# A change to a kernel

A Trainium2 kernel in raw Bass for eight cores. Each change is traced through the code before it is run; then its result is given, and at the end why.

## The inputs

From the reference program:

~~~python
kernel_name = 'mk_recurrent_d1_jaxref_1024_852f9b'
~~~

The reference program's inputs, by name, type and shape, before any split over the cores:

~~~text
L0_attn_x: float32 [8, 4096, 1024]
L0_attn_ln_gamma: float32 [1024]
L0_attn_ln_beta: float32 [1024]
L0_attn_in_proj_w: float32 [1024, 4096]
L0_attn_conv_w: float32 [2048, 1, 4]
L0_attn_conv_b: float32 [2048]
L0_attn_x_proj_w: float32 [2048, 32]
L0_attn_dt_proj_w: float32 [2048, 2048]
L0_attn_dt_proj_b: float32 [2048]
L0_attn_A_log: float32 [2048, 16]
L0_attn_D_param: float32 [2048]
L0_attn_out_proj_w: float32 [2048, 1024]
L0_ffn_weight: float32 [1024, 1024]
L0_ffn_aux_weight1: float32 [1024, 1024]
L0_ffn_aux_weight2: float32 [1024, 1024]
L0_ffn_bias: float32 [1024]
~~~

## The kernel

This version passes the check below. Parts that the changes do not touch are left out, as marked.

~~~python
import numpy as np
import ml_dtypes
from contextlib import ExitStack
import concourse.bass as bass
import concourse.mybir as mybir
from concourse.bass_utils import run_bass_kernel_spmd
F32 = mybir.dt.float32
BF16 = mybir.dt.bfloat16
AF = mybir.ActivationFunctionType
ALU = mybir.AluOpType
D, DI, S, T = 1024, 2048, 16, 4096
NJ, NK = DI // 128, D // 128
TS = 1024
HT = TS // 2
NCH = T // TS
NQ = NCH * NJ
NT = T // 128
TT = TS // 128
EPS = 1e-5
CLAMP = 20.0
P_CB, P_DTB, P_GAM, P_BET, P_D = 0, 16, 32, 40, 48
C_EPS, C_EPS2, C_ONE, C_CL = 0, 1, 2, 3
NW = 2 * NK * 128
LNJ = (0, 1, 3, 4, 9, 10, 12, 14)
LNT = tuple(j + 1 for j in LNJ)
LATE = ((0,) * 9 + (3, 1) + (0,) * 5,
        (0, 0, 3, 3, 1, 3, 3, 1, 0, 3, 1, 3, 3, 1, 3, 0))
MJ = (1, 2, 3, 4)
OJ = tuple(range(5, 16))
NO = len(OJ)
def items(j):
    if j < 7:
        return [j]
    if j == 7:
        return [7, 8]
    return [j + 1] if j < 15 else []
class Slot:
    def __init__(self, q):
        c, j = divmod(q, NJ)
        self.c, self.j, self.q = c, j, q
        front = c < NCH - 1
        self.its = [(c + 1) * NJ + i for i in items(j)] if front else []
        self.ln = c < NCH - 2 and j in LNJ
        self.lt = c < NCH - 2 and j in LNT
        self.n = (c + 2) * TT + LNJ.index(j) if self.ln else None
        self.nt = (c + 2) * TT + LNT.index(j) if self.lt else None
        two = len(self.its) == 2
        spill = front and j == 8
        last = front and j == NJ - 1
        b = LATE[c < NCH - 2][j] if front else 0
        self.p_d = 4 if last else 3 if spill else b - 1
        self.a_d = (self.p_d + 4, self.p_d + 6)
        k = self.p_d + 7
        self.a_sp = (k, k + 1, k + 2)
        self.v_mx = max(11, k + 3) if front else 11
        if last:
            self.p_t, self.a_xh, self.a_xn = 10, (13, 14), 15
        else:
            self.p_t, self.a_xh, self.a_xn = 4 + b, (9 + b // 2, 10 + b // 2), \
                11 + b // 2
        if self.lt:
            self.p_u, self.p_v, self.a_u = 9 + b // 2, 11 + b // 2, 12 + b // 2
            self.a_v, self.p_z, self.a_z = 15, 16, 19
        elif spill:
            self.p_u, self.p_v, self.a_u = 10, 12, 14
            self.a_v, self.p_z, self.a_z = 15, 16, 19
        elif two:
            self.p_u, self.p_v, self.a_u, self.a_v = 13, 16, 16, 20
            self.p_z = self.a_z = None
        else:
            self.p_u, self.p_v, self.a_u = 3 + b, 6 + b, 7 + b
            self.a_v = self.p_z = max(11, 10 + b)
            self.a_z = self.a_v + 4
        self.two, self.spill, self.last = two, spill, last
def z_of(q):
    s = Slot(q)
    if s.c == NCH - 1 or s.j == 0:
        return None
    if s.last:
        return (s.c + 2) * NJ - 1
    return s.its[0] - 1
def bank_order():
    for n in range(TT):
        yield "T", n
    for i in range(NJ):
        yield "u", i
        yield "z", i
        yield "v", i
        if i % 2 == 0 and i:
            yield "T", TT + i // 2 - 1
    yield "x", 0
    yield "d", 0
    yield "T", 2 * TT - 1
    for q in range(NQ):
        c, j = divmod(q, NJ)
        if c < NCH - 1 and j == NJ - 1:
            yield "x", c + 1
        if q + 1 < NQ:
            yield "d", q + 1
        if c < NCH - 2 and j in LNT:
            yield "T", (c + 2) * TT + LNT.index(j)
        if c < NCH - 1:
            its = [(c + 1) * NJ + i for i in items(j)]
            if j == 8:
                yield "z", its[0] - 1
            for i in its:
                yield "u", i
                yield "v", i
                if len(its) < 2 or i == its[0]:
                    yield "z", i
        elif j in MJ:
            for m in range(4):
                yield "m", 4 * (j - 1) + m
        elif j in OJ:
            yield "f", OJ.index(j)
            yield "s", OJ.index(j)
def bank_set(kind, n):
    if kind == "u" and n < NJ:
        return 0
    if kind == "z" and n < NJ or kind == "T" and n < 2 * TT:
        return 1
    return 2 if kind == "x" and n == 0 else 3
def number_groups():
    made, grp = [0] * 4, {}
    for key in bank_order():
        grp[key] = made[bank_set(*key)]
        made[bank_set(*key)] += 1
    return grp
GRP = number_groups()
def build_program():
    nc = bass.Bass("TRN2", target_bir_lowering=False,
                   dynamic_dma_scratch_size=1024)
    def din(name, shape, dt=F32):
        return nc.dram_tensor(name, list(shape), dt, kind="ExternalInput").ap()
    x_tm = din("x_tm", [T, D])
    win_t = din("win_t", [NJ, 128, NW])
    wdt_t = din("wdt_t", [NJ, 128, DI])
    wz_t = din("wz_t", [40, 128, D])
    xpw_t = din("xpw_t", [128, NJ * S])
    cw_t = din("cw_t", [128, 4 * NJ])
    alog_t = din("alog_t", [128, NJ * S])
    prm_t = din("prm_t", [128, 64])
    fb_t = din("fb_t", [3, D])
    msk_t = din("msk_t", [3, 3])
    idb_t = din("idb_t", [128, 128], BF16)
    out_tm = nc.dram_tensor("out_tm", [T, D], F32, kind="ExternalOutput").ap()
    def scr(name, shape, dt=BF16):
        return nc.dram_tensor(name, list(shape), dt, kind="Internal").ap()
    win_sp = scr("win_sp", [NJ, 128, NW])
# ... lines 150 to 152 left out
    fb_sp = scr("fb_sp", [3, D])
    xn_sp = scr("xn_sp", [128, NT, D])
    xh_sp = scr("xh_sp", [128, NCH, TT * D])
    sz_sp = scr("sz_sp", [128, NJ, T])
    b_sp = scr("b_sp", [NCH, S, TS])
    yb_sp = scr("yb_sp", [128, NT, NJ, 128])
    with ExitStack() as stack:
        e = stack.enter_context
        def sb(name, shape, dt=BF16):
            return e(nc.sbuf_tensor(name, list(shape), dt))
# ... lines 163 to 204 left out
        psf = e(nc.psum_tensor("psf", [128, 4096], F32))
        blk = e(nc.Block())
        def prmv(i):
            return prm[:, i:i + 1]
        def cl(i):
            return cells[:, i:i + 1]
        dab = [psf[:, i * TS:(i + 1) * TS] for i in range(2)]
        yps = psf[:, 2 * TS:3 * TS]
        def bank(p, kind, n):
            b = 2 * bank_set(kind, n) + p
            return psf[:, b * HT:(b + 1) * HT]
        def b_sem(sm, p, kind, n):
            return sm[2 * bank_set(kind, n) + p]
        x0 = brep.rearrange("p s t -> p (s t)").bitcast(F32).rearrange(
            "p (n d) -> p n d", n=TT)
# ... lines 220 to 241 left out
        xnt = brep[:, 8:12].rearrange("p s t -> p (s t)").rearrange(
            "p (n k t) -> p n k t", n=4, k=NK)
        def sem(name):
            return e(nc.semaphore(name))
        def sems(name, n=2):
            return [sem(f"{name}{i}") for i in range(n)]
        c_ld = sem("c_ld")
        v_c, g_c, a_c = sem("v_c"), sem("g_c"), sem("a_c")
        p_b, e_b = sems("p_b", 8), sems("e_b", 8)
        d_x0, d_x = sems("d_x0", TT), sems("d_x")
        v_st, a_lr, a_rr, v_nm, a_mu, a_mr, a_nm = (sem(n) for n in (
            "v_st", "a_lr", "a_rr", "v_nm", "a_mu", "a_mr", "a_nm"))
        v_bs, v_c2, g_s = sem("v_bs"), sem("v_c2"), sem("g_s")
        d_xns, d_xhs, d_xh = sems("d_xns"), sem("d_xhs"), sem("d_xh")
        d_wi, v_cw = sems("d_wi", 3), sem("v_cw")
        d_wis, d_win = sems("d_wis"), sems("d_win")
        d_wds, d_wdt = sem("d_wds"), sem("d_wdt")
        g_cd, d_cds, d_cd = sem("g_cd"), sem("d_cds"), sem("d_cd")
        d_wst, a_wz, d_wzs = sem("d_wst"), sem("a_wz"), sem("d_wzs")
        d_fbs, d_fb = sem("d_fbs"), sem("d_fb")
        a_hi, a_ho = sem("a_hi"), sem("a_ho")
        d_szs, d_sz = sems("d_szs"), sem("d_sz")
        d_bst, d_br = sems("d_bst"), sems("d_br", 4)
        a_n0 = sem("a_n0")
        a_rl, a_ex, a_ln = sem("a_rl"), sem("a_ex"), sem("a_ln")
        v_dl, a_zs = sem("v_dl"), sem("a_zs")
        g_w, g_b, a_da, v_h, a_hs = (sem(n) for n in (
            "g_w", "g_b", "a_da", "v_h", "a_hs"))
        p_y, p_ud, v_yb, d_yb = (sem(n) for n in (
            "p_y", "p_ud", "v_yb", "d_yb"))
        d_w3, d_wt, d_wo = sem("d_w3"), sems("d_wt"), sem("d_wo")
        d_ybt, d_xnt, d_xo = sems("d_ybt", 4), sems("d_xnt", 4), sems("d_xo", 4)
        d_out = sems("d_out", 4)
        d_xno, d_ybs, d_xos, d_outs = (sem(n) for n in (
            "d_xno", "d_ybs", "d_xos", "d_outs"))
        a_sis, v_ts, g_xs = sem("a_sis"), sem("v_ts"), sem("g_xs")
        p_f, a_th, a_si, p_s, v_t, g_x = (sem(n) for n in (
            "p_f", "a_th", "a_si", "p_s", "v_t", "g_x"))
        def filled(h, i, kind, n):
            h.wait_ge(b_sem(p_b, i, kind, n), GRP[kind, n] + 1)
        def read_out(h, i, kind, n):
            h.wait_ge(b_sem(e_b, i, kind, n), GRP[kind, n] + 1)
        def lnf_of(n):
            return n % 2 if n < TT else 1
        def pieces(q):
            return [p for p in (2 * (q - 28), 2 * (q - 28) + 1) if 0 <= p < 40]
        @blk.sync
        def _(h):
            for t, src in ((prm, prm_t), (cw, cw_t), (idb, idb_t),
                           (msk, msk_t), (fbx[0:3, 0:D], fb_t),
                           (wst[:, 0:NJ * S], xpw_t)):
                h.dma_start(out=t[:] if src is not fb_t else t,
                            in_=src).then_inc(c_ld, 16)
            h.dma_start(out=aneg.rearrange("p j s -> p (j s)"),
                        in_=alog_t).then_inc(c_ld, 16)
            def load_w(i):
                h.dma_start(out=wsg[i % 3], in_=win_t[i] if i < NJ else
                            wdt_t[i - NJ]).then_inc(d_wi[i % 3], 16)
            def load_x(n):
                if n >= 2 * TT + 2:
                    h.wait_ge(a_nm, n - 2 * TT - 1)
                elif n >= TT + 2:
                    h.wait_ge(v_nm, n - 1)
                h.dma_start(out=xb[:, n % 2, :], in_=x_tm[
                    n * 128:(n + 1) * 128, :]).then_inc(d_x[n % 2], 16)
            def store_ln(n):
                read_out(h, 1, "T", n)
                h.dma_start(out=xn_sp[:, n, :], in_=lnf[:, lnf_of(n)].rearrange(
                    "p k t -> p (k t)")).then_inc(d_xns[lnf_of(n)], 16)
                if n >= TT:
                    read_out(h, 0, "T", n)
                    c, t = divmod(n, TT)
                    h.dma_start(out=xh_sp[:, c, t * D:(t + 1) * D],
                                in_=lnf[:, 0].rearrange(
                                    "p k t -> p (k t)")).then_inc(d_xhs, 16)
            def load_xh(c):
                h.wait_ge(d_xhs, 16 * TT * c)
                filled(h, 1, "z", c * NJ - 1)
                h.dma_start(out=xh.rearrange("p a k t -> p (a k t)"),
                            in_=xh_sp[:, c, :]).then_inc(d_xh, 16)
            def store_sz(i):
                c, j = divmod(i, NJ)
                if i >= NJ:
                    h.wait_ge(a_zs, i - NJ + 1)
                for p in range(2):
                    if i < NJ:
                        read_out(h, p, "z", i)
                    h.dma_start(out=sz_sp[:, j, c * TS + p * HT:
                                          c * TS + (p + 1) * HT],
                                in_=szo[:, p, :]).then_inc(d_szs[p], 16)
            def load_sz(q):
                c, j = divmod(q, NJ)
                for p in range(2):
                    h.wait_ge(d_szs[p], 16 * (q + 1))
                if q:
                    h.wait_ge(v_yb, q)
                h.dma_start(out=szr[:], in_=sz_sp[
                    :, j, c * TS:(c + 1) * TS]).then_inc(d_sz, 16)
            def store_b(c):
                for p in range(2):
                    read_out(h, p, "x", c)
                    h.dma_start(out=b_sp[c, :, p * HT:(p + 1) * HT],
                                in_=bsb[:, p, :]).then_inc(d_bst[p], 16)
                for p in range(2):
                    h.wait_ge(d_bst[p], 16 * (c + 1))
            def load_b(c, g):
                if c:
                    h.wait_ge(g_b, 8 * (NJ * c - 1) + 2 * (g + 1))
                h.dma_start(
                    out=brep[:, 4 * g:4 * g + 4, :].rearrange(
                        "p s t -> p (s t)"),
                    in_=b_sp[c, 4 * g:4 * g + 4, :].rearrange(
                        "(o s) t -> o (s t)", o=1).broadcast_to(
                            [128, 4 * TS])).then_inc(d_br[g], 16)
            def load_item(i):
                filled(h, 1, "z", i - 2)
                h.wait_ge(d_wis[i % 2], 16 * 8)
                h.dma_start(out=win[:, i % 2].rearrange(
                    "p a k m -> p (a k m)"),
                    in_=win_sp[i % NJ]).then_inc(d_win[i % 2], 16)
            def load_cd(i):
                h.wait_ge(d_cds, 16 * 4)
                if i > NJ:
                    filled(h, 1, "v", i - 1)
                h.dma_start(out=cdg.rearrange("p i c -> p (i c)"),
                            in_=cd_sp[:, i % NJ, :]).then_inc(d_cd, 16)
            def store_y(q):
                c, j = divmod(q, NJ)
                h.wait_ge(v_yb, q + 1)
                h.dma_start(out=yb_sp[:, c * TT:(c + 1) * TT, j, :],
                            in_=yb.rearrange("p (n t) -> p n t", n=TT)
                            ).then_inc(d_yb, 16)
# ... lines 374 to 402 left out
            nst = 0
            def stage(src):
                nonlocal nst
                if nst:
                    h.wait_ge(a_wz, nst)
                else:
                    h.wait_ge(v_c, 1)
                h.dma_start(out=wst[:], in_=src).then_inc(d_wst, 16)
                nst += 1
            stage(wdt_t[1][:, 0:D])
            load_cd(NJ)
            store_sz(NJ - 1)
            h.wait_ge(v_cw, NJ + 1)
            h.dma_start(out=wdt_sp[0], in_=wdt.rearrange(
                "p k m -> p (k m)")).then_inc(d_wds, 16)
            store_b(0)
            for g in range(4):
                load_b(0, g)
            load_sz(0)
            stage(wdt_t[1][:, D:2 * D])
            store_ln(2 * TT - 1)
            load_xh(1)
            load_item(NJ)
            def load_os(o):
                if o == 0:
                    filled(h, 1, "m", 2 * NK - 1)
                    h.wait_ge(d_yb, 16 * (NCH - 1) * NJ)
                    for p in range(2):
                        h.wait_ge(d_szs[p], 16 * NQ)
                    h.wait_ge(a_wz, 30 + 40)
                if o >= 2:
                    filled(h, 1, "s", o - 2)
                h.dma_start(out=xns[o % 2].rearrange("p k t -> p (k t)"),
                            in_=xn_sp[:, o, :]).then_inc(d_xno, 16)
                h.dma_start(out=ybs[:, o % 2].rearrange("p j t -> p (j t)"),
                            in_=yb_sp[:, o].rearrange("p j t -> p (j t)")
                            ).then_inc(d_ybs, 16)
            def load_xos(o):
                if o:
                    h.wait_ge(d_outs, 16 * o)
                h.dma_start(out=xos[:], in_=x_tm[
                    o * 128:(o + 1) * 128, :]).then_inc(d_xos, 16)
            def store_os(o):
                h.wait_ge(g_xs, o + 1)
                h.dma_start(out=out_tm[o * 128:(o + 1) * 128, :],
                            in_=xos[:]).then_inc(d_outs, 16)
                if o + 1 < NO:
                    load_xos(o + 1)
            def store_wdt(t):
                h.wait_ge(a_wz, 2 * t)
                h.dma_start(out=wdt_sp[t], in_=wdt.rearrange(
                    "p k m -> p (k m)")).then_inc(d_wds, 16)
            def store_wz(p):
                h.wait_ge(a_wz, 30 + p + 1)
                h.dma_start(out=wz_sp[p], in_=wcb[:]).then_inc(d_wzs, 16)
            store_wdt(1)
            xnx = 2 * TT
            load_x(xnx)
            xnx += 1
            for q in range(NQ):
                s = Slot(q)
                c, j = s.c, s.j
                if q + 2 < NJ:
                    stage(wdt_t[q + 2][:, 0:D])
                if pieces(q):
                    stage(wz_t[pieces(q)[0]])
                if s.two:
                    load_item(s.its[1])
                if s.spill:
                    load_cd(s.its[0])
# ... lines 473 to 506 left out
                if s.its and s.its[-1] % NJ != NJ - 1:
                    load_item(s.its[-1] + 1)
                if c < NCH - 2 and j == NJ - 1:
                    load_xh(c + 2)
                    load_item((c + 2) * NJ)
                    load_cd((c + 2) * NJ)
                if q + 2 < NJ:
                    store_wdt(q + 2)
                if c == NCH - 1:
                    if j == 0:
                        h.wait_ge(d_wzs, 16 * 40)
                        h.wait_ge(d_xhs, 16 * (NT - TT))
                        h.wait_ge(d_xns[0], 16 * TT // 2)
                        h.wait_ge(d_xns[1], 16 * (NT - TT // 2))
                        for k in range(NK):
                            h.dma_start(out=w3[:, k, :],
                                        in_=wz_sp[k]).then_inc(d_w3, 16)
                        filled(h, 1, "v", NQ - 1)
                        filled(h, 1, "z", NQ - 1)
                        h.wait_ge(d_fbs, 16)
                        h.dma_start(out=fb3, in_=fb_sp).then_inc(d_fb, 16)
                        for m in range(2):
                            h.dma_start(out=win[:, m, 0].rearrange(
                                "p k m -> p (k m)"),
                                in_=wz_sp[NK + m]).then_inc(d_wt[m], 16)
                        h.wait_ge(p_ud, (NCH - 1) * NJ)
                        for k in range(NJ):
                            h.dma_start(out=wout[:, k, :],
                                        in_=wz_sp[24 + k]).then_inc(d_wo, 16)
                    if j in MJ:
                        for m in range(4 * (j - 1), 4 * j):
                            if m + 2 < 2 * NK:
                                filled(h, 1, "m", m)
                                h.dma_start(out=win[:, m % 2, 0].rearrange(
                                    "p k m -> p (k m)"),
                                    in_=wz_sp[NK + m + 2]).then_inc(
                                        d_wt[m % 2], 16)
                    if j in OJ:
                        load_os(OJ.index(j))
                        if j == OJ[0]:
                            load_xos(0)
                    if j - 1 in OJ:
                        store_os(OJ.index(j - 1))
            store_y(NQ - 1)
            store_os(NO - 1)
            def load_o(o):
                t = NO + o
                if o == 0:
                    h.wait_ge(g_b, 8 * NQ)
                if o >= 4:
                    h.wait_ge(p_f, 2 * (o - 3))
                    h.wait_ge(p_s, 2 * (o - 3))
                h.dma_start(out=xnt[:, o % 4].rearrange("p k t -> p (k t)"),
                            in_=xn_sp[:, t, :]).then_inc(d_xnt[o % 4], 16)
                if o == 0:
                    h.wait_ge(d_yb, 16 * (NQ - 1))
                if t == (NCH - 1) * TT:
                    h.wait_ge(d_yb, 16 * NQ)
                h.dma_start(out=ybt[:, o % 4].rearrange("p j t -> p (j t)"),
                            in_=yb_sp[:, t].rearrange("p j t -> p (j t)")
                            ).then_inc(d_ybt[o % 4], 16)
                if o == 0:
                    h.wait_ge(p_ud, NQ)
                if o >= 4:
                    h.wait_ge(d_out[o % 4], 16 * (o // 4))
                h.dma_start(out=xo[:, o % 4, :], in_=x_tm[
                    t * 128:(t + 1) * 128, :]).then_inc(d_xo[o % 4], 16)
            for o in range(2):
                load_o(o)
            for o in range(NT - NO):
                if o + 2 < NT - NO:
                    load_o(o + 2)
                h.wait_ge(g_x, o + 1)
                t = NO + o
                h.dma_start(out=out_tm[t * 128:(t + 1) * 128, :],
                            in_=xo[:, o % 4, :]).then_inc(d_out[o % 4], 16)
            for p in range(4):
                h.wait_ge(d_out[p], 16 * ((NT - NO - p + 3) // 4))
            h.wait_ge(d_outs, 16 * NO)
        @blk.vector
        def _(h):
# ... lines 588 to 596 left out
            def stats(n, src):
                for p in range(2):
                    i = h.bn_stats(bst[:, n % 2, p, :],
                                   src[:, p * HT:(p + 1) * HT])
                i.then_inc(v_bs, 1)
                h.wait_ge(v_bs, n + 1)
                h.bn_aggr(st[:, n, :], bst[:, n % 2].rearrange(
                    "p a b -> p (a b)")).then_inc(v_st, 1)
            def norm(n, src):
                h.wait_ge(a_rr, n + 1)
                h.wait_ge(v_st, n + 1)
                for p in range(2):
                    if n:
                        filled(h, p, "T", n - 1)
                    i = h.tensor_scalar(
                        ln_tm[:, p, :], src, st[:, n, 0:1],
                        rr[:, n, 1 - p:2 - p], ALU.subtract, ALU.mult)
                i.then_inc(v_nm, 1)
# ... lines 615 to 626 left out
            def cast(i):
                h.wait_ge(d_wi[i % 3], 16 * (i // 3 + 1))
                if i < NJ:
                    if i >= 2:
                        filled(h, 1, "z", i - 2)
                        h.wait_ge(d_wis[i % 2], 16 * (i // 2))
                    dst = win[:, i % 2].rearrange("p a k m -> p (a k m)")
                else:
                    dst = wdt.rearrange("p k m -> p (k m)")
                h.tensor_copy(dst, wsg[i % 3]).then_inc(v_cw, 1)
# ... lines 637 to 645 left out
                def bias_step(i):
                    nonlocal nb
                    i.then_inc(v_c2, 1)
                    nb += 1
                    h.wait_ge(v_c2, nb)
# ... lines 651 to 674 left out
            def delta(d):
                h.wait_ge(a_ln, d + 1)
                h.tensor_tensor(dl[:, d % 2, :], dl[:, d % 2, :], sp[:],
                                ALU.max).then_inc(v_dl, 1)
            def gate(q):
                h.wait_ge(p_ud, q + 1)
                h.wait_ge(p_y, S * (q + 1))
                h.wait_ge(d_sz, 16 * (q + 1))
                if q:
                    h.wait_ge(d_yb, 16 * q)
                h.tensor_tensor(yb[:], yps, szr[:], ALU.mult).then_inc(v_yb, 1)
            def product(o, p):
                filled(h, p, "s", o)
                h.wait_ge(a_sis, o + 1)
                g = gts[:, p * HT:(p + 1) * HT]
                h.tensor_tensor(g, bank(p, "s", o), g, ALU.mult).then_inc(
                    b_sem(e_b, p, "s", o), 1)
            delta(0)
            tile_xh(2 * TT - 1)
            for q in range(NQ):
                sl = Slot(q)
                c, j, n = sl.c, sl.j, sl.n
                for s in range(S):
                    m = q * S + s
                    h.wait_ge(a_da, m + 1)
                    if s % 2 == 0:
                        h.wait_ge(g_b, m // 2 + 1)
                    if m >= 8:
                        h.wait_ge(p_y, m - 7)
                        if m % 4 == 0 and m // 4 - 2 < (NCH - 1) * NJ * 4:
                            h.wait_ge(a_hs, m // 4 - 1)
                    if c and s % 4 == 0:
                        h.wait_ge(a_hs, 4 * (q - NJ) + s // 4 + 1)
                    h.tensor_tensor_scan(
                        hb[:, m % 8, :], dab[m % 2], pbf[
                            :, m // 2 % 3, s % 2, :],
                        0.0 if c == 0 else hst[:, j, s:s + 1],
                        ALU.mult, ALU.add).then_inc(v_h, 1)
                    if s == 1 and q:
                        gate(q - 1)
                    if s == 1 and sl.ln:
                        h.wait_ge(d_x[n % 2], 16 * ((n - TT) // 2 + 1))
                        stats(n, xb[:, n % 2, :])
                    if q + 1 < NQ and s == sl.v_mx:
                        delta(q + 1)
                    if c == NCH - 1 and j in OJ and s in (14, 15):
                        product(OJ.index(j), s - 14)
            gate(NQ - 1)
            for o in range(NT - NO):
                h.wait_ge(a_si, o + 1)
                for p in range(2):
                    b = 4 + 2 * (o % 2) + p
                    g = gt[:, o % 2, p * HT:(p + 1) * HT]
                    h.wait_ge(p_s, 2 * o + p + 1)
                    h.tensor_tensor(g, psf[:, b * HT:(b + 1) * HT], g,
                                    ALU.mult).then_inc(v_t, 1)
        @blk.scalar
        def _(h):
            h.wait_ge(c_ld, 16 * 7)
            an = aneg.rearrange("p j s -> p (j s)")
            h.activation(an, an, AF.Exp).then_inc(a_c, 1)
            h.wait_ge(v_c, 1)
            def roots(n):
                h.wait_ge(v_st, n + 1)
                h.activation(lr[:, n, 0:1], st[:, n, 1:2], AF.Ln,
                             bias=cl(C_EPS))
                h.activation(lr[:, n, 1:2], st[:, n, 1:2], AF.Ln,
                             bias=cl(C_EPS2), scale=1.0 + EPS).then_inc(
                                 a_lr, 1)
                h.wait_ge(a_lr, n + 1)
                h.activation(rr[:, n, :], lr[:, n, :], AF.Exp,
                             scale=-0.5).then_inc(a_rr, 1)
            def tile_xh(n, k0=0, k1=NK):
                if k0 == 0:
                    filled(h, 0, "T", n)
                if n < TT:
                    dst = xh[:, n]
                else:
                    dst = lnf[:, 0]
                    if k0 == 0:
# ... lines 755 to 762 left out
            def mean_r(n, k):
                if k == 0:
                    h.wait_ge(a_rr, n + 1)
                    h.activation(nmr[:, n, :], rr[:, n, :], AF.Identity,
                                 scale=st[:, n, 0:1]).then_inc(a_mu, 1)
                else:
                    h.wait_ge(a_mu, n - 2 * TT + 1)
                    h.activation(nmr[:, n, :], nmr[:, n, :], AF.Identity,
                                 scale=-1.0).then_inc(a_mr, 1)
            def norm(n, p):
                h.wait_ge(a_mr, n - 2 * TT + 1)
                filled(h, p, "T", n - 1)
                h.activation(ln_tm[:, p, :], xb[:, n % 2, :], AF.Identity,
                             bias=nmr[:, n, 1 - p:2 - p],
                             scale=rr[:, n, 1 - p:2 - p]).then_inc(
                                 a_nm if p else a_n0, 1)
            def tile_xn(n):
                filled(h, 1, "T", n)
                if n >= TT:
                    h.wait_ge(d_xns[1], 16 * (n - TT // 2))
                elif n >= 2:
                    h.wait_ge(d_xns[n % 2], 16 * (n // 2))
                h.activation(lnf[:, lnf_of(n)].rearrange("p k t -> p (k t)"),
                             bank(1, "T", n).bitcast(BF16), AF.Copy).then_inc(b_sem(e_b, 1, "T", n), 1)
# ... lines 787 to 805 left out
            def z_out(i):
                for p in range(2):
                    filled(h, p, "z", i)
                    if i:
                        h.wait_ge(d_szs[p], 16 * i)
                    h.activation(szo[:, p, :], bank(p, "z", i), AF.Silu).then_inc(
                        b_sem(e_b, p, "z", i), 1)
            def z_raw(i, p):
                filled(h, p, "z", i)
                if i > NJ:
                    h.wait_ge(a_zs, i - NJ)
                h.activation(zf[:, p, :], bank(p, "z", i),
                             AF.Identity).then_inc(b_sem(e_b, p, "z", i), 1)
            def z_silu(i):
                for p in range(2):
                    read_out(h, p, "z", i)
                    h.wait_ge(d_szs[p], 16 * i)
                h.activation(szo.rearrange("p a t -> p (a t)"),
                             zf.rearrange("p a t -> p (a t)"),
                             AF.Silu).then_inc(a_zs, 1)
# ... lines 826 to 835 left out
            def b_out(c, p):
                filled(h, p, "x", c)
                if c:
                    h.wait_ge(d_bst[p], 16 * c)
                h.activation(bsb[:, p, :], bank(p, "x", c)[0:S, :],
                             AF.Copy).then_inc(b_sem(e_b, p, "x", c), 1)
# ... lines 842 to 905 left out
            def keep(g):
                q, k = divmod(g, 4)
                h.wait_ge(v_h, 4 * g + 4)
                h.activation(hst[:, q % NJ, 4 * k:4 * k + 4],
                             hb[:, 4 * (g % 2):4 * (g % 2) + 4, TS - 1],
                             AF.Copy).then_inc(a_hs, 1)
            def conv_wdt(t, k):
                if k == 0:
                    filled(h, 1, "d", t - 1)
                    h.wait_ge(d_wds, 16 * t)
                h.wait_ge(d_wst, 16 * (2 * t - 1 + k))
                h.activation(wdt[:, 8 * k:8 * k + 8, :].rearrange(
                    "p k m -> p (k m)"), wst[:], AF.Copy).then_inc(a_wz, 1)
            def ffn_w_out(m):
                dst = vv if m < NK else mm
                for p in range(2):
                    filled(h, p, "m", m)
                    h.activation(dst[:, m % NK, p * HT:(p + 1) * HT],
                                 bank(p, "m", m), AF.Copy).then_inc(b_sem(e_b, p, "m", m), 1)
            def conv_wz(p):
                h.wait_ge(d_wst, 16 * (30 + p + 1))
                if p:
                    h.wait_ge(d_wzs, 16 * p)
                h.activation(wcb[:], wst[:], AF.Copy).then_inc(a_wz, 1)
            def ffn_out(o):
                if o:
                    h.wait_ge(g_xs, o)
                for p in range(2):
                    filled(h, p, "f", o)
                    h.activation(gts[:, p * HT:(p + 1) * HT],
                                 bank(p, "f", o), AF.Tanh).then_inc(
                                     b_sem(e_b, p, "f", o), 1)
                for p in range(2):
                    read_out(h, p, "f", o)
                h.activation(gts, gts, AF.Silu).then_inc(a_sis, 1)
            conv_wdt(1, 0)
            sl = None
            for q in range(NQ):
                pv, sl = sl, Slot(q)
                c, j, n, nt, its = sl.c, sl.j, sl.n, sl.nt, sl.its
                for s in range(S):
                    m = q * S + s
                    decay(q, s)
                    if m >= 5 and m % 4 == 1 and m // 4 - 1 < (
                            NCH - 1) * NJ * 4:
                        keep(m // 4 - 1)
                    if q == 0 and s == 2:
# ... lines 953 to 970 left out
                    if sl.lt and s in sl.a_xh:
                        k = sl.a_xh.index(s)
                        tile_xh(nt, 4 * k, 4 * k + 4)
                    if sl.lt and s == sl.a_xn:
# ... lines 975 to 977 left out
                    if q + 1 < NQ:
                        if s in sl.a_d:
                            dt_out(q + 1, sl.a_d.index(s))
                        if s in sl.a_sp:
                            sp_step(q + 1, sl.a_sp.index(s))
                    if sl.two:
                        i = its[0]
                        if s in (8, 9):
                            u_out(i, s - 8)
                        if s == 10:
                            v_out(i)
                            z_silu(i - 1)
                        if s in (14, 15):
                            z_raw(i, s - 14)
                    elif sl.spill and s in (11, 12):
                        z_raw(its[0] - 1, s - 11)
                    if its and s in (sl.a_u, sl.a_u + 1):
                        u_out(its[-1], s - sl.a_u)
                    if its and s == sl.a_v:
                        v_out(its[-1])
                        if z_of(q) is not None:
                            z_silu(z_of(q))
                    if its and not sl.two and s in (sl.a_z, sl.a_z + 1):
                        z_raw(its[-1], s - sl.a_z)
                    if sl.last and s == 7:
                        z_silu(z_of(q))
                    if q + 2 < NJ and s in (12, 15):
                        conv_wdt(q + 2, (s - 12) // 3)
                    if pieces(q) and s in (4, 14):
                        conv_wz(pieces(q)[(s - 4) // 10])
                    if c == NCH - 1 and j - 1 in MJ and s == 1:
                        ffn_w_out(4 * (j - 1) - 1)
                    if c == NCH - 1 and j in MJ and s in (8, 11, 14):
                        ffn_w_out(4 * (j - 1) + (s - 8) // 3)
                    if c == NCH - 1 and j in OJ and s == 11:
                        ffn_out(OJ.index(j))
            for o in range(NT - NO):
                if o >= 2:
                    h.wait_ge(g_x, o - 1)
                if o == 0:
                    h.wait_ge(p_ud, NQ)
                for p in range(2):
                    h.wait_ge(p_f, 2 * o + p + 1)
                    b = 2 * (o % 2) + p
                    h.activation(gt[:, o % 2, p * HT:(p + 1) * HT],
                                 psf[:, b * HT:(b + 1) * HT],
                                 AF.Tanh).then_inc(a_th, 1)
                h.wait_ge(a_th, 2 * (o + 1))
                h.activation(gt[:, o % 2, :], gt[:, o % 2, :],
                             AF.Silu).then_inc(a_si, 1)
        @blk.tensor
        def _(h):
            def fill(p, kind, n):
                if GRP[kind, n]:
                    h.wait_ge(b_sem(e_b, p, kind, n), GRP[kind, n])
            def tile_t(n):
                if n < 2 * TT:
                    h.wait_ge(v_nm, n + 1)
                else:
                    h.wait_ge(a_n0, n - 2 * TT + 1)
                    h.wait_ge(a_nm, n - 2 * TT + 1)
                for p in range(2):
                    fill(p, "T", n)
                    for k in range(NK):
                        i = h.transpose(bank(p, "T", n).bitcast(BF16)[:, k * 128:(k + 1) * 128],
                                        ln_tm[:, p, k * 128:(k + 1) * 128],
                                        idb[:])
                    i.then_inc(b_sem(p_b, p, "T", n), 1)
            def in_proj(kind, i, p):
                if p == 0 and kind == "u":
                    if i < NJ:
                        h.wait_ge(v_cw, i + 1)
                    else:
                        h.wait_ge(d_win[i % 2], 16 * (i // 2 - NJ // 2 + 1))
                        h.wait_ge(d_xh, 16 * (i // NJ))
                fill(p, kind, i)
                for k in range(NK):
                    x = h.matmul(bank(p, kind, i).rearrange("p (a t) -> p a t", a=4),
                                 win[:, i % 2, 0 if kind == "u" else 1, k, :],
                                 xh[:, 4 * p:4 * p + 4, k, :],
                                 start=(k == 0), stop=(k == NK - 1))
                x.then_inc(b_sem(p_b, p, kind, i), 1)
# ... lines 1060 to 1075 left out
            def x_proj(c, p):
                read_out(h, p, "v", c * NJ + NJ - 1)
                fill(p, "x", c)
                for k in range(NJ):
                    x = h.matmul(bank(p, "x", c)[0:S, :], xp3[:, k, :],
                                 uc[:, c % 2, k, p * HT:(p + 1) * HT],
                                 start=(k == 0), stop=(k == NJ - 1))
                x.then_inc(b_sem(p_b, p, "x", c), 1)
            def x_part(k):
                for p in range(2):
                    read_out(h, p, "v", k)
                    x = h.matmul(bank(p, "x", 0)[0:S, :], xp3[:, k, :],
                                 uc[:, 0, k, p * HT:(p + 1) * HT],
                                 start=(k == 0), stop=(k == NJ - 1))
                    if k == NJ - 1:
                        x.then_inc(b_sem(p_b, p, "x", 0), 1)
# ... lines 1092 to 1115 left out
                        x.then_inc(p_ud, 1)
                x.then_inc(p_y, 1)
            def y_first(q):
                c, j = divmod(q, NJ)
                if q:
                    h.wait_ge(v_yb, q)
                else:
                    for p in range(2):
                        read_out(h, p, "x", 0)
                for p in range(2):
                    h.matmul(yps[:, p * HT:(p + 1) * HT], ddg[:, j, :],
                             uc[:, c % 2, j, p * HT:(p + 1) * HT],
                             start=True, stop=False)
            def ffn_w(m):
                h.wait_ge(d_wt[m % 2], 16 * (m // 2 + 1))
                if m == 0:
                    h.wait_ge(d_w3, 16 * NK)
                for p in range(2):
                    if m == NK:
                        read_out(h, 0, "m", NK - 1)
                        read_out(h, 1, "m", NK - 1)
                    fill(p, "m", m)
                    for k in range(NK):
                        x = h.matmul(bank(p, "m", m), win[:, m % 2, 0, k, :],
                                     (w3 if m < NK else vv)[
                                         :, k, p * HT:(p + 1) * HT],
                                     start=(k == 0), stop=(k == NK - 1))
                    x.then_inc(b_sem(p_b, p, "m", m), 1)
            def ffn_tile(o):
                if o == 0:
                    h.wait_ge(d_fb, 16)
                    for p in range(2):
                        read_out(h, p, "m", 2 * NK - 1)
                h.wait_ge(d_xno, 16 * (o + 1))
                for p in range(2):
                    fill(p, "f", o)
                    for k in range(NK):
                        h.matmul(bank(p, "f", o), xns[o % 2][:, k, :],
                                 mm[:, k, p * HT:(p + 1) * HT],
                                 start=(k == 0), stop=False)
                    h.matmul(bank(p, "f", o), one3[:],
                             fb3[:, p * HT:(p + 1) * HT], start=False,
                             stop=True).then_inc(b_sem(p_b, p, "f", o), 1)
            def out_tile(o):
                if o == 0:
                    h.wait_ge(d_wo, 16 * NJ)
                h.wait_ge(d_ybs, 16 * (o + 1))
                for p in range(2):
                    fill(p, "s", o)
                    for k in range(NJ):
                        h.matmul(bank(p, "s", o), ybs[:, o % 2, k, :],
                                 wout[:, k, p * HT:(p + 1) * HT],
                                 start=(k == 0), stop=False)
                    for k in range(4):
                        x = h.matmul(
                            bank(p, "s", o)[:, k * 128:(k + 1) * 128],
                            xns[o % 2][:, 4 * p + k, :], idb[:], start=False,
                            stop=(k == 3))
                    x.then_inc(b_sem(p_b, p, "s", o), 1)
            h.wait_ge(c_ld, 16 * 7)
            h.wait_ge(v_c, 1)
            for n in range(TT):
                tile_t(n)
            for p in range(2):
                read_out(h, p, "T", TT - 1)
            for i in range(NJ):
                for kind in ("u", "z"):
                    for p in range(2):
                        in_proj(kind, i, p)
                for p in range(2):
                    conv(i, p)
                if i:
                    x_part(i - 1)
                if i % 2 == 0 and i:
                    tile_t(TT + i // 2 - 1)
            x_part(NJ - 1)
            for p in range(2):
                dt_proj(0, p)
            tile_t(2 * TT - 1)
            h.wait_ge(g_c, 1)
            sl = None
            for q in range(NQ):
# ... lines 1198 to 1202 left out
                y_first(q)
                for s in range(S):
                    y_sum(q, s)
                    if pv and pv.two and s + 16 in (pv.p_v, pv.p_v + 1):
                        conv(pv.its[1], s + 16 - pv.p_v)
                    if sl.last and s in (1, 2):
                        x_proj(c + 1, s - 1)
                    if q + 1 < NQ and sl.p_d >= 0 and s in (
                            sl.p_d, sl.p_d + 1):
                        dt_proj(q + 1, s - sl.p_d)
                    if sl.lt and s == sl.p_t:
                        tile_t(sl.nt)
                    if sl.two:
                        i = its[0]
                        if s in (4, 5):
                            in_proj("u", i, s - 4)
                        if s in (7, 8):
                            conv(i, s - 7)
                        if s == 10:
                            in_proj("z", i, 0)
                            in_proj("z", i, 1)
                    if sl.spill and s == 7:
                        in_proj("z", its[0] - 1, 0)
                        in_proj("z", its[0] - 1, 1)
                    if its and s in (sl.p_u, sl.p_u + 1):
                        in_proj("u", its[-1], s - sl.p_u)
                    if its and s in (sl.p_v, sl.p_v + 1):
                        conv(its[-1], s - sl.p_v)
                    if its and not sl.two and s == sl.p_z:
                        in_proj("z", its[-1], 0)
                        in_proj("z", its[-1], 1)
                    if c == NCH - 1 and j in MJ and s in (4, 7, 10, 13):
                        ffn_w(4 * (j - 1) + (s - 4) // 3)
                    if c == NCH - 1 and j in OJ and s == 8:
                        ffn_tile(OJ.index(j))
                    if c == NCH - 1 and j in OJ and s == 11:
                        out_tile(OJ.index(j))
                if its and not sl.two and sl.p_z == S:
                    for p in range(2):
                        in_proj("z", its[-1], p)
            h.wait_ge(d_wo, 16 * NJ)
            h.wait_ge(d_fb, 16)
            for p in range(2):
                read_out(h, p, "s", NO - 1)
            for o in range(NT - NO):
                h.wait_ge(d_xnt[o % 4], 16 * (o // 4 + 1))
                if o < 2:
                    h.wait_ge(a_da, NQ * S)
                    h.wait_ge(v_h, NQ * S)
                else:
                    h.wait_ge(a_th, 2 * (o - 1))
                for p in range(2):
                    b = 2 * (o % 2) + p
                    for k in range(NK):
                        h.matmul(psf[:, b * HT:(b + 1) * HT], xnt[:, o % 4, k],
                                 mm[:, k, p * HT:(p + 1) * HT],
                                 start=(k == 0), stop=False)
                    h.matmul(psf[:, b * HT:(b + 1) * HT], one3[:],
                             fb3[:, p * HT:(p + 1) * HT], start=False,
                             stop=True).then_inc(p_f, 1)
                h.wait_ge(d_ybt[o % 4], 16 * (o // 4 + 1))
                if o == 0:
                    h.wait_ge(v_yb, NQ)
                elif o >= 2:
                    h.wait_ge(v_t, 2 * (o - 1))
                for p in range(2):
                    b = 4 + 2 * (o % 2) + p
                    for k in range(NJ):
                        h.matmul(psf[:, b * HT:(b + 1) * HT], ybt[:, o % 4, k],
                                 wout[:, k, p * HT:(p + 1) * HT],
# ... lines 1273 to 1280 left out
        def _(h):
# ... lines 1282 to 1298 left out
            h.wait_ge(a_c, 1)
            an = aneg.rearrange("p j s -> p (j s)")
            h.tensor_scalar(an, an, -1.0, None, ALU.mult).then_inc(g_c, 1)
            def w_mul(d):
                c, j = divmod(d, NJ)
                h.wait_ge(v_dl, d + 1)
                if d >= 2:
                    h.wait_ge(g_b, 8 * (d - 1))
                if d < 2:
                    h.wait_ge(d_fbs, 16)
                h.tensor_tensor(wu[:, d % 2, :], dl[:, d % 2, :],
                                uc[:, c % 2, j, :], ALU.mult).then_inc(g_w, 1)
            def add_x(o):
                for p in range(2):
                    read_out(h, p, "s", o)
                h.wait_ge(d_xos, 16 * (o + 1))
                h.tensor_tensor(xos[:], xos[:], gts, ALU.add).then_inc(
                    g_xs, 1)
            w_mul(0)
            for q in range(NQ):
                c, j = divmod(q, NJ)
                h.wait_ge(g_w, q + 1)
                for k in range(8):
                    m = q * S + 2 * k
                    if j == 0 and k % 2 == 0:
                        h.wait_ge(d_br[k // 2], 16 * (c + 1))
                    if m >= 6:
                        h.wait_ge(v_h, m - 4)
                    h.tensor_tensor(
                        pbf[:, m // 2 % 3], wu[:, q % 2, None, :].broadcast_to(
                            [128, 2, TS]),
                        brep[:, 2 * k:2 * k + 2, :], ALU.mult).then_inc(
                            g_b, 1)
                    if c == NCH - 1 and k == 3 and j - 1 in OJ:
                        add_x(OJ.index(j - 1))
                if q + 1 < NQ:
                    w_mul(q + 1)
            add_x(NO - 1)
            for o in range(NT - NO):
                h.wait_ge(v_t, 2 * (o + 1))
                h.wait_ge(d_xo[o % 4], 16 * (o // 4 + 1))
                h.tensor_tensor(xo[:, o % 4, :], xo[:, o % 4, :],
                                gt[:, o % 2, :], ALU.add).then_inc(g_x, 1)
    return nc
_CACHE = {}
def _get_program():
    if "nc" not in _CACHE:
        _CACHE["nc"] = build_program()
    return _CACHE["nc"]
def kernel(L0_attn_x, L0_attn_ln_gamma, L0_attn_ln_beta, L0_attn_in_proj_w,
           L0_attn_conv_w, L0_attn_conv_b, L0_attn_x_proj_w, L0_attn_dt_proj_w,
           L0_attn_dt_proj_b, L0_attn_A_log, L0_attn_D_param, L0_attn_out_proj_w,
           L0_ffn_weight, L0_ffn_aux_weight1, L0_ffn_aux_weight2, L0_ffn_bias):
    f32 = np.float32
    def lay(a):
        return np.ascontiguousarray(a, dtype=f32)
    def vec_t(v, nt):
        return lay(np.asarray(v, f32).reshape(nt, 128).T)
    def tiles_t(w):
        kk, m = w.shape[0] // 128, w.shape[1] // 128
        return lay(w.reshape(kk, 128, m, 128).transpose(2, 1, 0, 3)).reshape(
            m, 128, kk * 128)
    x = np.asarray(L0_attn_x, f32)
    B = x.shape[0]
    prm = np.zeros((128, 64), f32)
    prm[:, 0:16] = vec_t(L0_attn_conv_b, NJ)
    prm[:, 16:32] = vec_t(L0_attn_dt_proj_b, NJ)
    prm[:, 32:40] = vec_t(L0_attn_ln_gamma, NK)
# ... lines 1367 to 1397 left out
    res = run_bass_kernel_spmd(nc, in_maps, core_ids=list(range(B)))
    return np.stack([np.asarray(res.results[b]["out_tm"]) for b in range(B)],
                    axis=0)
~~~

## The check

Each version is built for the chip and then run in the instruction-level simulator with its race detector on. The run must end, and the outputs must be finite and agree with the reference within bounds. A version can fail by a data race, a semaphore race, a deadlock, NaN or inf, wrong values, a read of memory that it has not written, or a refusal by the build. The simulator fills memory that was never written with NaN and refuses most reads of bytes that still belong to an earlier tile.

## Change 1, to the kernel above

~~~diff
--- before.py
+++ after.py
@@ -27,13 +27,15 @@
         (0, 0, 3, 3, 1, 3, 3, 1, 0, 3, 1, 3, 3, 1, 3, 0))
 MJ = (1, 2, 3, 4)
 OJ = tuple(range(5, 16))
-NO = len(OJ)
+NO = 2 * len(OJ)
 def items(j):
     if j < 7:
         return [j]
     if j == 7:
         return [7, 8]
     return [j + 1] if j < 15 else []
+def tiles(j):
+    return (2 * (j - OJ[0]), 2 * (j - OJ[0]) + 1) if j in OJ else ()
 class Slot:
     def __init__(self, q):
         c, j = divmod(q, NJ)
@@ -112,8 +114,9 @@
             for m in range(4):
                 yield "m", 4 * (j - 1) + m
         elif j in OJ:
-            yield "f", OJ.index(j)
-            yield "s", OJ.index(j)
+            for o in tiles(j):
+                yield "f", o
+                yield "s", o
 def bank_set(kind, n):
     if kind == "u" and n < NJ:
         return 0
@@ -272,8 +275,8 @@
         d_w3, d_wt, d_wo = sem("d_w3"), sems("d_wt"), sem("d_wo")
         d_ybt, d_xnt, d_xo = sems("d_ybt", 4), sems("d_xnt", 4), sems("d_xo", 4)
         d_out = sems("d_out", 4)
-        d_xno, d_ybs, d_xos, d_outs = (sem(n) for n in (
-            "d_xno", "d_ybs", "d_xos", "d_outs"))
+        d_xno, d_ybs = sems("d_xno"), sems("d_ybs")
+        d_xos, d_outs = sem("d_xos"), sem("d_outs")
         a_sis, v_ts, g_xs = sem("a_sis"), sem("v_ts"), sem("g_xs")
         p_f, a_th, a_si, p_s, v_t, g_x = (sem(n) for n in (
             "p_f", "a_th", "a_si", "p_s", "v_t", "g_x"))
@@ -433,10 +436,10 @@
                 if o >= 2:
                     filled(h, 1, "s", o - 2)
                 h.dma_start(out=xns[o % 2].rearrange("p k t -> p (k t)"),
-                            in_=xn_sp[:, o, :]).then_inc(d_xno, 16)
+                            in_=xn_sp[:, o, :]).then_inc(d_xno[o % 2], 16)
                 h.dma_start(out=ybs[:, o % 2].rearrange("p j t -> p (j t)"),
                             in_=yb_sp[:, o].rearrange("p j t -> p (j t)")
-                            ).then_inc(d_ybs, 16)
+                            ).then_inc(d_ybs[o % 2], 16)
             def load_xos(o):
                 if o:
                     h.wait_ge(d_outs, 16 * o)
@@ -541,12 +544,14 @@
                                     "p k m -> p (k m)"),
                                     in_=wz_sp[NK + m + 2]).then_inc(
                                         d_wt[m % 2], 16)
+                    for o in tiles(j):
+                        load_os(o)
+                    if j == OJ[0]:
+                        load_xos(0)
+                    if j - 1 in OJ:
+                        store_os(tiles(j - 1)[1])
                     if j in OJ:
-                        load_os(OJ.index(j))
-                        if j == OJ[0]:
-                            load_xos(0)
-                    if j - 1 in OJ:
-                        store_os(OJ.index(j - 1))
+                        store_os(tiles(j)[0])
             store_y(NQ - 1)
             store_os(NO - 1)
             def load_o(o):
@@ -717,8 +722,13 @@
                         stats(n, xb[:, n % 2, :])
                     if q + 1 < NQ and s == sl.v_mx:
                         delta(q + 1)
-                    if c == NCH - 1 and j in OJ and s in (14, 15):
-                        product(OJ.index(j), s - 14)
+                    if c == NCH - 1 and j in OJ and s in (9, 10):
+                        product(tiles(j)[0], s - 9)
+                    if c == NCH - 1 and j in OJ and s == 15:
+                        product(tiles(j)[1], 0)
+                    if c == NCH - 1 and j - 1 in OJ and s == 0:
+                        product(tiles(j - 1)[1], 1)
+            product(NO - 1, 1)
             gate(NQ - 1)
             for o in range(NT - NO):
                 h.wait_ge(a_si, o + 1)
@@ -1009,8 +1019,8 @@
                         ffn_w_out(4 * (j - 1) - 1)
                     if c == NCH - 1 and j in MJ and s in (8, 11, 14):
                         ffn_w_out(4 * (j - 1) + (s - 8) // 3)
-                    if c == NCH - 1 and j in OJ and s == 11:
-                        ffn_out(OJ.index(j))
+                    if c == NCH - 1 and j in OJ and s in (6, 13):
+                        ffn_out(tiles(j)[s // 13])
             for o in range(NT - NO):
                 if o >= 2:
                     h.wait_ge(g_x, o - 1)
@@ -1146,7 +1156,7 @@
                     h.wait_ge(d_fb, 16)
                     for p in range(2):
                         read_out(h, p, "m", 2 * NK - 1)
-                h.wait_ge(d_xno, 16 * (o + 1))
+                h.wait_ge(d_xno[o % 2], 16 * (o // 2 + 1))
                 for p in range(2):
                     fill(p, "f", o)
                     for k in range(NK):
@@ -1159,7 +1169,7 @@
             def out_tile(o):
                 if o == 0:
                     h.wait_ge(d_wo, 16 * NJ)
-                h.wait_ge(d_ybs, 16 * (o + 1))
+                h.wait_ge(d_ybs[o % 2], 16 * (o // 2 + 1))
                 for p in range(2):
                     fill(p, "s", o)
                     for k in range(NJ):
@@ -1233,10 +1243,10 @@
                         in_proj("z", its[-1], 1)
                     if c == NCH - 1 and j in MJ and s in (4, 7, 10, 13):
                         ffn_w(4 * (j - 1) + (s - 4) // 3)
-                    if c == NCH - 1 and j in OJ and s == 8:
-                        ffn_tile(OJ.index(j))
-                    if c == NCH - 1 and j in OJ and s == 11:
-                        out_tile(OJ.index(j))
+                    if c == NCH - 1 and j in OJ and s in (3, 10):
+                        ffn_tile(tiles(j)[s // 10])
+                    if c == NCH - 1 and j in OJ and s in (6, 13):
+                        out_tile(tiles(j)[s // 13])
                 if its and not sl.two and sl.p_z == S:
                     for p in range(2):
                         in_proj("z", its[-1], p)
@@ -1329,8 +1339,10 @@
                             [128, 2, TS]),
                         brep[:, 2 * k:2 * k + 2, :], ALU.mult).then_inc(
                             g_b, 1)
-                    if c == NCH - 1 and k == 3 and j - 1 in OJ:
-                        add_x(OJ.index(j - 1))
+                    if c == NCH - 1 and k == 2 and j - 1 in OJ:
+                        add_x(tiles(j - 1)[1])
+                if c == NCH - 1 and j in OJ:
+                    add_x(tiles(j)[0])
                 if q + 1 < NQ:
                     w_mul(q + 1)
             add_x(NO - 1)
~~~

### Trace

1. Hunks in order.
   - `NO` becomes 2*11 = 22, and `tiles(j)` gives (0,1) for j=5 up to (20,21) for j=15.
   - `bank_order` yields f,s,f,s per slot on bank set 3 (PSUM banks 6, 7).
   - `d_xno` and `d_ybs` become two semaphores each.
   - `load_os` posts by parity.
   - Sync issues two loads, then `store_os(tiles(j-1)[1])`, then `store_os(tiles(j)[0])`.
   - Vector products move to s=9, 10, 15 and the next slot's s=0, with `product(NO-1, 1)` after the loop.
   - ScalarE `ffn_out` runs at s=6 and 13. PE `ffn_tile` runs at 3 and 10, `out_tile` at 6 and 13.
   - GpSimd `add_x` runs at k=2 (odd tile of slot j-1) and after k=7 (even tile of slot j).

2. Tile ranges. The loop handles tiles 0..21. `load_os(0)` waits `d_yb` for 16*48, so all 24 tiles of chunks 0..2 are stored, and 21 < 24. `xn_sp` is covered at j=0 by `d_xns[0]` at 16*4 and `d_xns[1]` at 16*28. The tail handles t=22..31, ten tiles; t=24 falls on o=2 and takes the wait `d_yb, 16 * NQ`. The final `d_out` waits are 3,3,2,2 times 16 for p=0..3, which matches o=0..9.

3. Bank order against PE issue. In chunk 3 `front` is false, so `p_d` = -1 and `a_d` = (3,5). The order lists d(q+1), f, s, f, s. The PE call for `p_d` < 0 lies in lines left out (1198-1202), before `y_first`; that d comes first there is not shown, but `dt_proj` at `p_d` >= 0 cannot cover it. The printed PE order after that is f(2t) at s=3, s(2t) at 6, f(2t+1) at 10, s(2t+1) at 13: the numbering agrees.

4. Does f(2t) at s=3 hang on the drain of d(q+1)? Its p=1 fill needs `dt_out(q+1, 1)` on ScalarE at s=5. PE has by then issued `y_sum` 0..3 of the slot. Vector at m waits `p_y` >= m-7, so scans up to about s=10 need nothing past s=3. ScalarE therefore reaches s=5 (decay's own waits are left out). The f read-out comes at s=6, later than both. No loop.

5. Slot boundary. `y_first(q)` waits `v_yb, q`, and `gate(q-1)` sits at Vector s=1 of slot q. The new product at s=0 precedes that gate, so could it need PE work of slot q? It waits for s(2t-1), issued by PE at s=13 of slot j-1, and `a_sis`, from ScalarE s=13 of slot j-1. Both lie ahead of `y_first(q)`'s position, so it completes. The d(q+1) fill for bank 7 is then released by this same product at s=0, whose scan needs `delta(q)` from slot q-1.

6. Middle slot, first tile (2t).
   - `ffn_out(2t)` at s=6 waits `g_xs` >= 2t, which is `add_x(2t-1)` at k=2 of slot j.
   - That needs the product of step 5 and `d_xos` at 16*2t, posted by `load_xos(2t-1)` inside `store_os(2t-2)` at the end of Sync's slot j-1.
   - k=2 itself waits `v_h` >= 16q, which is the previous slot.
   - Vector products at s=9, 10 wait for `out_tile(2t)` (PE s=6, needing scan 6 at most) and `a_sis` 2t+1.
   
   Closed by these lines.

7. Second tile (2t+1). PE at s=10 fills f(2t+1) after products at Vector s=9 and 10; scan 10 needs `p_y` at slot count 4 only. ScalarE s=13 waits `g_xs` >= 2t+1, `add_x(2t)`, placed after k=7. That k waits `v_h` >= 16q+10, met by scan 9. `add_x(2t)` also needs `load_xos(2t)`, issued by `store_os(2t-1)` in Sync slot j, which waits `g_xs` 2t, given at k=2. PE s=13 then gets the tanh read-out; decay(13) precedes `ffn_out` on ScalarE. Vector reaches s=15 after decay 15. No cycle.

8. `gts` is one buffer. Tanh overwrites it only after `g_xs` >= o, so `add_x(o-1)` has read it. Products wait `a_sis`, and `add_x` waits both `e_b` counts. The split product (s=15, then s=0) is still covered because `add_x` reads both halves' counts.

9. Sync loads. At slot j, `load_os(2t)` and `load_os(2t+1)` wait `filled(h, 1, "s", o - 2)`; the p=1 group is the last reader of xns/ybs[o%2], and matmuls complete in order. The later wait is for PE s=13 of slot j-1. Both tiles can be in flight at once, and the Trainium skill's DMA page warns that two DMAs on one semaphore can mix partial counts; here each parity has its own, waited at 16*(o//2+1), and the next load on that parity follows the consumer. `load_os(1)` now goes out a slot earlier. Its aliases are partly unseen; it follows `load_os(0)`'s waits for m 15, `d_szs`, `d_yb` and `a_wz` 70, so it sits behind the end of those phases.

10. Does `store_os(tiles(j)[0])` block Sync too long? It waits `add_x(2t)`, inside slot q. The unseen Sync lines of slot q+1 serve `gate(q+1)` and other work of slot q+2 or later. `gate(q+1)` at slot q+2 comes later than that. No product or `add_x(2t)` needs a Sync action of slot q+1.

11. `xos`: store order is 0; 1,2; 3,4; ... 19,20; 21 after the loop. Each `load_xos(o)` waits `d_outs` 16*o, so one transfer is in flight.

12. Tail. `product(NO-1, 1)` precedes `gate(NQ-1)`; PE's s(21) is issued at s=13 and needs no gate. PE then waits `read_out` of s(21) on both banks before the tail, so banks 6, 7 are safe. `add_x(NO-1)` follows, then `store_os(21)`. The first slot (j=5): f(0) waits `read_out` of m 15, ScalarE s=1 of that slot, ahead of `ffn_out(0)` at s=6.

13. Operand legality: no new shape; GpSimd still adds `xos` and `gts`, used as SBUF before. Two more semaphores are added.

14. Weighing: no fault was found. The riskiest access is the doubled reuse of `gts` and banks 6/7, closed by `h.wait_ge(g_xs, o)` and the `fill` counts; what remains is the unseen aliasing behind the earlier `load_os(1)` and the unseen PE lines. The forecast is a pass.

Verdict before the run: it passes the check (chance of passing: 86 in 100).

### Result

The version passed the check. It also gave the right result on a Trainium2 chip.

## Why change 1 passed

A near version failed with a semaphore race:

~~~text
SemaphoreRace: PE (I-22936) waits for semaphore $208 d_xno >= 16, which can be met by SP (I-1595) (incremented it to 16) and also by SP (I-1597) (incremented it to 32): on hardware the wait may pass after either.
~~~

From that version to this one:

~~~diff
--- before.py
+++ after.py
@@ -276,6 +276,6 @@
         d_ybt, d_xnt, d_xo = sems("d_ybt", 4), sems("d_xnt", 4), sems("d_xo", 4)
         d_out = sems("d_out", 4)
-        d_xno, d_ybs, d_xos, d_outs = (sem(n) for n in (
-            "d_xno", "d_ybs", "d_xos", "d_outs"))
+        d_xno, d_ybs = sems("d_xno"), sems("d_ybs")
+        d_xos, d_outs = sem("d_xos"), sem("d_outs")
         a_sis, v_ts, g_xs = sem("a_sis"), sem("v_ts"), sem("g_xs")
         p_f, a_th, a_si, p_s, v_t, g_x = (sem(n) for n in (
@@ -437,8 +437,8 @@
                     filled(h, 1, "s", o - 2)
                 h.dma_start(out=xns[o % 2].rearrange("p k t -> p (k t)"),
-                            in_=xn_sp[:, o, :]).then_inc(d_xno, 16)
+                            in_=xn_sp[:, o, :]).then_inc(d_xno[o % 2], 16)
                 h.dma_start(out=ybs[:, o % 2].rearrange("p j t -> p (j t)"),
                             in_=yb_sp[:, o].rearrange("p j t -> p (j t)")
-                            ).then_inc(d_ybs, 16)
+                            ).then_inc(d_ybs[o % 2], 16)
             def load_xos(o):
                 if o:
@@ -1157,5 +1157,5 @@
                     for p in range(2):
                         read_out(h, p, "m", 2 * NK - 1)
-                h.wait_ge(d_xno, 16 * (o + 1))
+                h.wait_ge(d_xno[o % 2], 16 * (o // 2 + 1))
                 for p in range(2):
                     fill(p, "f", o)
@@ -1170,5 +1170,5 @@
                 if o == 0:
                     h.wait_ge(d_wo, 16 * NJ)
-                h.wait_ge(d_ybs, 16 * (o + 1))
+                h.wait_ge(d_ybs[o % 2], 16 * (o // 2 + 1))
                 for p in range(2):
                     fill(p, "s", o)
~~~

The riskiest place is `load_os`. Sync now issues `for o in tiles(j): load_os(o)`, so an even and an odd tile can be in flight together. Their guard, `filled(h, 1, "s", o - 2)`, orders a load only behind the tile two earlier.

With `d_xno` single, PE's wait for 16 could be filled by increments of either load. The near version failed on this: "which can be met by SP (I-1595) (incremented it to 16) and also by SP (I-1597) (incremented it to 32)". These are likely the `xns` loads of tiles 0 and 1. The deciding rule is in the message and in the Trainium skill's DMA page: each DMA's 16 is up to sixteen separate +1 completions, so each in-flight slot that is waited for on its own needs its own semaphore.

Here the load increments `d_xno[o % 2]` and PE waits for `16 * (o // 2 + 1)`. The next load of that parity, of tile `o + 2`, follows `out_tile(o)`, which PE issues after `ffn_tile(o)` has passed its wait. `d_ybs` is split likewise; a version that splits `d_xno` alone is not shown.

The earlier kernel used single counters with one load per slot. Printed `load_os` lines order load 1 neither behind PE's wait for tile 0 nor behind load 0's increments, so what protected it likely lies in left-out Sync lines. `d_xos` may stay single, because `load_xos` waits `d_outs, 16 * o`.

The trace in hindsight. The forecast was right, and by the real cause. Step 9 decided it: both tiles in flight, a semaphore per parity, the next load behind the consumer. Step 14 nevertheless named `gts` and banks 6/7 as the riskiest access, while the near version failed at the loads of step 9.

Step 7 is false in "scan 10 needs `p_y` at slot count 4 only". The wait is `p_y, m - 7`, so the slot count is 3. The conclusion stands.

Step 3 left the place of `dt_proj` for `p_d` = -1 to left-out lines, step 4 left decay's waits to them, and step 9 the aliases behind the earlier `load_os(1)`. The simulator pass settles these for the simulated run. On the chip, the right result shows only that the runs made there were correct.

To carry over. When a change puts two DMA loads in flight where one was, check that each in-flight buffer that is waited for on its own has its own semaphore and that the next load on it is ordered behind the consumer's wait or behind the increments that the wait counts.
